# A change to a kernel

A Trainium2 kernel in raw Bass. Each change is traced through the code before it is run; then its result is given, and at the end why.

## The inputs

The reference program's inputs, by name, type and shape:

~~~text
L0_attn_hidden_states: float32 [1, 1024, 256]
L0_attn_ln1_w: float32 [256]
L0_attn_W_in: float32 [256, 770]
L0_attn_conv_w: float32 [4, 512]
L0_attn_conv_b: float32 [512]
L0_attn_dt_bias: float32 [2]
L0_attn_A_log: float32 [2]
L0_attn_D: float32 [2]
L0_attn_norm_w: float32 [256]
L0_attn_W_out: float32 [256, 256]
L0_attn_ln2_w: float32 [256]
L0_attn_w1: float32 [256, 1024]
L0_attn_w3: float32 [256, 1024]
L0_attn_w2: float32 [1024, 256]
L0_ffn_factors: float32 [8, 256, 256]
L0_ffn_bias: float32 [256]
L1_attn_W_Q: float32 [32, 256, 64]
L1_attn_W_K: float32 [8, 256, 64]
L1_attn_W_V: float32 [8, 256, 64]
L1_attn_W_O: float32 [8, 64, 256]
L1_ffn_gate_w: float32 [8, 256]
L1_ffn_w1: float32 [8, 704, 256]
L1_ffn_w3: float32 [8, 704, 256]
L1_ffn_w2: float32 [8, 256, 704]
~~~

## The kernel

This version passes the check below. Parts that the changes do not touch are left out, as marked.

~~~python
from contextlib import ExitStack
import numpy as np
import concourse.bass as bass
from concourse import mybir
F32 = mybir.dt.float32
F32R = mybir.dt.float32r
BF16 = mybir.dt.bfloat16
I32 = mybir.dt.int32
U32 = mybir.dt.uint32
ALU = mybir.AluOpType
ACT = mybir.ActivationFunctionType
AX_X = mybir.AxisListType.X
P = 128
T = 1024
TT = T // P
D = 256
KD = D // P
GT = 4
GROUPS = TT // GT
GW = GT * P
# ... lines 21 to 29 left out
DH = 64
QH = 32 // HEADS
QKV = HEADS * DH
QB = QKV // P
E = 8
I = 704
# ... lines 36 to 48 left out
def build(nc, x_in, small_in, const_in, w_in, w_out, f_w13, f_w2, factors, ffn_bias, wq, wk, wv, wo,
          gate, m_w1, m_w3, m_w2, m_w2t, out):
    slots_in = nc.dram_tensor("expert_in", [SLOT_TILES * P, SLOT_W], F32, kind="Internal").ap()
    with ExitStack() as ctx:
# ... lines 53 to 71 left out
        FAC_AT = -(-KD * N_IN // 8) * 8
        WQ_AT = FAC_AT + RANK * KD * D
        qkv_w = [view(overlay(name, below, 3 * KD * QKV), 0, 3, KD * QKV)
                 for name, below in (("qkv_w_hi", WQ_AT + KD * QKV), ("qkv_w_lo", FAC_AT + KD * D))]
        hT_lo = view(overlay("hT_lo", WQ_AT + QH * KD * QKV + KD * T, KD * T), 0, KD, T)
# ... lines 77 to 81 left out
        at = 0
        win_sb = view(early, at, KD, N_IN); at += FAC_AT
        fac_sb = view(early, at, RANK, KD * D); at += RANK * KD * D
        wq_sb = view(early, at, QH, KD * QKV); at += QH * KD * QKV
        zs = view(early, at, KD, T); kv_at = at; at += KD * T
        yg = view(early, at, KD, T); at += KD * T
        xpad = view(early, at, CONV_BLOCKS, T + TAPS - 1); ffn_a = [view(early, at, FB, GW)]
        at += CONV_BLOCKS * (T + TAPS - 1)
        cv = view(early, at, CONV_BLOCKS, T); ffn_a.append(view(early, at, FB, GW))
        at += CONV_BLOCKS * T
        assert at <= 2 * E * KD * I
        mixed_w = view(early, FAC_AT, KD, D)
        qkv_src = [early[:, c:c + KD * QKV] for c in (WQ_AT, kv_at, kv_at + KD * QKV)]
        ew1 = view(early, 0, E, KD * I)
        ew3 = view(early, E * KD * I, E, KD * I)
        at = 0
        fw13 = mid[:, at:at + 2 * KD * FF].rearrange("p (w k n) -> p w k n", w=2, k=KD); at += 2 * KD * FF
        fw2 = view(mid, at, FB, D); at += FB * D
        wout_sb = view(mid, at, KD, D); at += KD * D
        tok = view(mid, at, 2, 2 * P); at += 4 * P
        ddx = view(mid, at, 2, H_SSD * P); at += 4 * P
        ramp = view(mid, at, 2, H_SSD * P); at += 4 * P
        decays = view(mid, at, 2, 4 * P); at += 8 * P
        mt = view(mid, at, 2, H_SSD * P); at += 4 * P
        ce = view(mid, at, 2, H_SSD * P); at += 4 * P
        sq = view(mid, at, 2, H_SSD * P); at += 4 * P
        state = view(mid, at, 2, H_SSD, P); at += 2 * H_SSD * P
        assert at <= E * IB * D
        qT = view(mid, 0, QB, T)
        v_sb = view(mid, 2 * QB * T, TT, QKV)
# ... lines 112 to 116 left out
        at = 0
        xs = view(work, at, 2, SLOT_W); at += 2 * SLOT_W
        eg = view(work, at, 2, IH); at += I
        ea = view(work, at, 2, I); at += 2 * I
        eaT = view(work, at, 2, IB, P); at += 2 * IB * P
        ey = view(work, at, 2, D); at += 2 * D
        assert at <= 7 * 1024
# ... lines 124 to 136 left out
        mhalf = sb("mhalf", TT)
# ... lines 138 to 145 left out
        psums = sb("psums", TT * HEADS)
# ... lines 147 to 169 left out
        with nc.sbuf_tensor("rows", [P, 2 * TT * D + KD * T + TT * SLOT_W], F32) as rows_t:
# ... lines 171 to 174 left out
            hT = view(hT_t, 0, KD, T)
# ... lines 176 to 181 left out
        split_w = [[view(split_t, (w * 2 + part) * KD * I, KD, I) for part in range(2)] for w in range(2)]
        xsT_t = sb("xsT", 4 * D, F32R)
        xsT = [[view(xsT_t, (2 * part + b) * D, KD, P) for b in range(2)] for part in range(2)]
        ps = ctx.enter_context(nc.psum_tensor("ps", [P, 8, 512], F32))
        s_x = [sem(f"x_loaded{g}") for g in range(GROUPS)]
# ... lines 187 to 194 left out
        s_pool0 = sem("pool_constants")
        s_var, s_rstd, s_hh, s_tr, s_hT = (sem(n) for n in (
            "variance", "rstd", "normalised", "transposed", "feature_major"))
# ... lines 198 to 209 left out
        s_xr = sem("x_plus_residual")
        s_gu, s_sg, s_fa, s_fo, s_x1 = (sem(n) for n in (
            "ffn_gate_up", "ffn_silu", "ffn_act", "ffn_out", "x1"))
        s_fsum, s_wqsum = sem("factors_summed"), sem("wq_summed")
        s_xb, s_mx, s_x2 = sem("x_plus_bias"), sem("mixing"), sem("x2")
# ... lines 215 to 222 left out
        s_slots, s_scat, s_table, s_dest = sem("slots"), sem("scattered"), sem("tile_table"), sem("destinations")
        s_now, s_idle = sem("slot_tails_ready"), sem("pool_waited")
        s_xs = [sem(f"slot_tile_loaded{b}") for b in range(2)]
        s_ext, s_exT, s_eg, s_eu, s_esg, s_ea = (sem(n) for n in (
            "slot_tile_transposed", "slot_tile_T", "expert_gate", "expert_up", "expert_silu", "expert_act"))
        s_eat, s_eaa, s_ead, s_ey, s_eyc = (sem(n) for n in (
            "act_transposed", "act_T_scalar", "act_T_vector", "expert_y", "expert_y_copied"))
        s_eys = sem("expert_y_scattered")
        s_xhi, s_eid = sem("slot_tile_hi"), sem("tile_experts")
        s_hTlo, s_fwhi, s_fwlo = sem("feature_major_lo"), sem("ffn_w_hi"), sem("ffn_w_lo")
        s_pwhi, s_pwlo = sem("qkv_w_hi"), sem("qkv_w_lo")
        s_whi = [sem(f"expert_w{w}_hi") for w in (1, 3)]
        s_wlo = [sem(f"expert_w{w}_lo") for w in (1, 3)]
# ... lines 236 to 241 stand in the diff
        def scalar_fills(q):
            return sum(is_k(i) or i % 2 == 0 for i in range(q + 1))
        def vector_fills(q):
            return sum(is_k(i) or i % 2 == 1 for i in range(q + 1))
        def qv_dst(q):
            g, j = divmod(q, 12)
            if j < 4:
                return qT[:, j, g * GW:(g + 1) * GW], float(DH) ** -0.5
            return v_sb[:, g * GT + j - 8, :], 1.0
        def k_parts(q):
            g, j = divmod(q, 12)
            c = slice(g * GW, (g + 1) * GW)
            for h in range(2):
                half, other = slice(h * DH, (h + 1) * DH), slice((1 - h) * DH, (2 - h) * DH)
                n = 2 * (j - 4) + h
# ... lines 257 to 262 stand in the diff
        @block.sync
        def _(sp):
            xv = x_in.rearrange("(t p) d -> p t d", p=P)
            for g in range(GROUPS):
                sp.dma_start(x[:, g * GT:(g + 1) * GT, :], xv[:, g * GT:(g + 1) * GT, :]).then_inc(s_x[g], 16)
            sp.dma_start(win_sb, w_in.rearrange("(k p) n -> p k n", p=P)).then_inc(s_win, 16)
            sp.dma_start(wout_sb, w_out.rearrange("(k p) n -> p k n", p=P)).then_inc(s_mixw, 16)
            sp.dma_start(fac_sb, factors).then_inc(s_fac, 16)
            sp.dma_start(wq_sb, wq).then_inc(s_wq, 16)
            sp.dma_start(fw13, f_w13).then_inc(s_ffnw, 16)
            sp.dma_start(fw2, f_w2.rearrange("(f p) n -> p f n", p=P)).then_inc(s_ffnw, 16)
            sp.dma_start(bias_sb[:, :], ffn_bias).then_inc(s_gate, 16)
# ... lines 275 to 283 left out
            sp.wait_ge(s_x1, TT)
# ... lines 285 to 328 left out
        def _(pool):
            n_pool = [0]
            def link(ins):
                n_pool[0] += 1
                ins.then_inc(s_pool, 1)
                pool.wait_ge(s_pool, n_pool[0])
            nc.gpsimd.memset(mhalf[:, :], -0.5).then_inc(s_pool0, 1)
            nc.gpsimd.memset(xpad[:, :, 0:TAPS - 1], 0.0).then_inc(s_pool0, 1)
            pool.wait_ge(s_pool0, 2)
            nc.gpsimd.memset(pad[:, 0:D], 0.0)
            nc.gpsimd.memset(pad[:, D + 1:D + 2], -1.0)
            nc.gpsimd.memset(pad[:, D + 2:], 0.0)
            def by_head(a):
                return a.rearrange("p (h l) -> p h l", h=H_SSD)
# ... lines 343 to 349 stand in the diff
                    pool.wait_ge(s_var2, g + 1)
                    nc.gpsimd.tensor_tensor(rstd2[:, c], veps2[:, c], mhalf[:, c],
                                            ALU.pow).then_inc(s_rstd2, 1)
            for g in range(GROUPS):
                rstds(PH_MIX, g)
            pool.wait_ge(s_const, 16)
            nc.gpsimd.tensor_copy(pad[:, D:D + 1], cst[:, C_TOKEN + TT:C_TOKEN + TT + 1]).then_inc(s_pad, 1)
            pool.wait_ge(s_fac, 16)
            for r in range(1, RANK):
                link(nc.gpsimd.tensor_tensor(fac_sb[:, 0], fac_sb[:, 0], fac_sb[:, r], ALU.add))
            nc.gpsimd.tensor_scalar(fac_sb[:, 0], fac_sb[:, 0], float(1.0 / np.sqrt(RANK)), None,
                                    ALU.mult).then_inc(s_fsum, 1)
# ... lines 362 to 383 left out
            nc.gpsimd.tensor_tensor(rstd2[:, :], veps2[:, :], mhalf[:, :], ALU.pow).then_inc(s_yr, 1)
            for g in range(GROUPS):
                rstds(PH_FFN, g)
            for t in range(TT):
                pool.wait_ge(s_r2, t + 1)
                nc.gpsimd.tensor_tensor(x[:, t, :], x[:, t, :], xn[:, t, :], ALU.add).then_inc(s_xr, 1)
            pool.wait_ge(s_wq, 16)
            for r in range(1, QH):
                ins = nc.gpsimd.tensor_tensor(wq_sb[:, 0], wq_sb[:, 0], wq_sb[:, r], ALU.add)
                if r < QH - 1:
                    link(ins)
            ins.then_inc(s_wqsum, 1)
            pool.wait_ge(s_gate, 32)
# ... lines 397 to 405 stand in the diff
                if m >= HEADS // 2:
                    pool.wait_ge(s_sc, 2 * (m - HEADS // 2) + 2)
                for h in range(2):
                    half, other = slice(h * DH, (h + 1) * DH), slice((1 - h) * DH, (2 - h) * DH)
                    nc.gpsimd.tensor_copy(q_split[half, 2 * pair + h, :],
                                          qT[half, pair, i * P:(i + 1) * P]).then_inc(s_qhi, 1)
                pool.wait_ge(s_qhi, 2 * m + 2)
                for h in range(2):
                    half, other = slice(h * DH, (h + 1) * DH), slice((1 - h) * DH, (2 - h) * DH)
                    nc.gpsimd.tensor_tensor(q_split[other, 2 * pair + h, :], qT[half, pair, i * P:(i + 1) * P],
                                            q_split[half, 2 * pair + h, :].bitcast(F32), ALU.subtract).then_inc(s_qs, 1)
                    pool.wait_ge(s_qs, 2 * m + h + 1)
            pool.wait_ge(s_padded, (E + 1) * 16)
            pool.wait_ge(s_rstd, GROUPS * PH_MOE)
# ... lines 420 to 423 left out
            for i in range(TT + 2):
# ... lines 425 to 434 left out
                if 1 <= i <= TT:
                    t = i - 1
                    pool.wait_ge(s_var, GROUPS * PH_MOE + t + 1)
                    nc.gpsimd.tensor_tensor(rstd[:, t:t + 1], veps[:, t:t + 1], mhalf[:, t:t + 1],
                                            ALU.pow).then_inc(s_rstd, 1)
                    pool.wait_ge(s_rstd, GROUPS * PH_MOE + t + 1)
# ... lines 441 to 445 left out
            def return_rows(i, b, first=False):
# ... lines 447 to 450 left out
                nc.gpsimd.tensor_tensor(rstd2[:, 0:1], mhalf[:, 0:1], mhalf[:, 0:1], ALU.mult).then_inc(s_idle, 1)
                nc.gpsimd.indirect_dma_start(
                    out=out, out_offset=bass.IndirectOffsetOnAxis(ap=dest_now[:, b:b + 1], axis=0),
                    in_=ey[:, b], in_offset=None, compute_op=ALU.add).then_inc(s_eys, 16)
            pool.wait_ge(s_out, (TT + 1) * 16)
            return_rows(0, 0, first=True)
            return_rows(1, 1)
            with pool.Fori(1, LAST // 2) as j:
                for b in range(2):
                    return_rows(2 * j + b, b)
            return_rows(LAST, 0)
        @block.scalar
        def _(act):
            n_act = [0]
            def link(ins):
                n_act[0] += 1
# ... lines 467 to 473 stand in the diff
                        last = nc.scalar.copy(dst, ps[:, k, :])
                    else:
                        last = nc.scalar.activation(dst, ps[:, k, :], ACT.Copy,
                                                    scale=small[:, scale_col + k:scale_col + k + 1])
                last.then_inc(s_hT, 1)
# ... lines 479 to 486 stand in the diff
                g, fb = IN_FILLS[q]
                act.wait_ge(s_proj, q + 1)
                bank = ps[:, 2 + q % 4, :]
                if fb < 2:
                    last = nc.scalar.activation(zs[:, fb, g * GW:(g + 1) * GW], bank, ACT.Silu)
                else:
                    c = fb - 2
                    nc.scalar.copy(xpad[:, c, TAPS - 1 + g * GW:TAPS - 1 + (g + 1) * GW], bank)
                    last = nc.scalar.activation(
                        cv[:, c, g * GW:(g + 1) * GW], bank, ACT.Identity,
                        scale=small[:, C_CONVW + 4 * c + 3:C_CONVW + 4 * c + 4],
                        bias=small[:, C_CONVB + c:C_CONVB + c + 1])
# ... lines 499 to 539 left out
            for f in range(FB):
                c = slice(f * P, (f + 1) * P)
                nc.scalar.copy(fw13_split[0][:, :, c], w13[:, :, c]).then_inc(s_fwhi, 1)
            feature_major(PH_FFN, 0, C_LN2)
            for q in range(GROUPS * FB):
                if FB + 2 <= q < FB + 5:
                    if q == FB + 2:
                        act.wait_ge(s_wqsum, 1)
                        act.wait_ge(s_kv, 32)
                        act.wait_ge(s_fsum, 1)
                    nc.scalar.copy(qkv_w[0][:, q - FB - 2, :], qkv_src[q - FB - 2]).then_inc(s_pwhi, 1)
                if q == FB:
                    feature_major(PH_FFN, 1, C_LN2)
                act.wait_ge(s_gu, q + 1)
# ... lines 554 to 563 stand in the diff
                    act.wait_ge(s_qkv, q + 1)
                    for half, hi, hi_other, lo in k_parts(q):
                        nc.scalar.copy(hi, ps[half, 2 + q % 6, :])
                        last = nc.scalar.copy(hi_other, ps[half, 2 + q % 6, :])
                    last.then_inc(s_qa, 1)
                elif q % 2 == 0:
                    act.wait_ge(s_qkv, q + 1)
                    dst, scale = qv_dst(q)
                    nc.scalar.activation(dst, ps[:, 2 + q % 6, :], ACT.Copy, scale=scale).then_inc(s_qa, 1)
            def attend(u):
                i, n = divmod(u, HEADS)
                w = (i + 1) * P
                act.wait_ge(s_max, u + 1)
# ... lines 577 to 579 left out
                nc.scalar.activation(probs[u % 4][:, 0:w], src, ACT.Exp, bias=nmax[:, u:u + 1],
                                     accum_out=psums[:, u:u + 1]).then_inc(s_pr, 1)
# ... lines 582 to 620 left out
            def expert_y(i, b, first=False):
# ... lines 622 to 625 left out
                nc.scalar.activation(ey[:, b], ps[:, 6, 0:D], ACT.Copy, scale=w_now[:, b:b + 1]).then_inc(s_eyc, 1)
# ... lines 627 to 634 left out
            def next_weights(i, first=False):
# ... lines 636 to 643 left out
                nc.scalar.copy(idle_act[:, 0:1], mhalf[:, 0:1])
# ... lines 645 to 649 left out
            nc.scalar.copy(idle_act[:, 1:2], mhalf[:, 0:1])
# ... lines 651 to 673 left out
        def _(dve):
# ... lines 675 to 680 left out
            def variances(ph, src, g):
                for t in range(g * GT, (g + 1) * GT):
                    if ph == PH_FFN:
                        dve.wait_ge(s_r2, t + 1)
                    elif ph == PH_FAC:
                        dve.wait_ge(s_x1, t + 1)
                    elif ph == PH_ATT:
                        dve.wait_ge(s_x2, t + 1)
                    ins = V.bn_stats(stats[:, t, :], src[:, t, :])
                link(ins)
                for t in range(g * GT, (g + 1) * GT):
                    ins = V.bn_aggr(mv[:, t, :], stats[:, t, :])
                link(ins)
                c = slice(g * GT, (g + 1) * GT)
                if ph == PH_FFN:
                    link(V.tensor_tensor(veps2[:, c], mv[:, c, 0], mv[:, c, 0], ALU.mult))
                    V.scalar_tensor_tensor(veps[:, c], mv[:, c, 1], EPS, veps2[:, c], ALU.add,
                                           ALU.add).then_inc(s_var, 1)
# ... lines 699 to 708 stand in the diff
                    else:
                        V.tensor_scalar(hh[:, t, :], src[:, t, :], mv[:, t, 0:1], rstd[:, t:t + 1],
                                        ALU.subtract, ALU.mult).then_inc(s_hh, 1)
            for g in range(GROUPS):
                dve.wait_ge(s_x[g], 16)
                variances(PH_MIX, x, g)
            for g in range(GROUPS):
                c = slice(g * GT, (g + 1) * GT)
                dve.wait_ge(s_rstd, g + 1)
# ... lines 718 to 725 stand in the diff
                    V.tensor_scalar(hh[:, t, :], x[:, t, :], mv[:, t, 0:1], rstd2[:, t:t + 1],
                                    ALU.subtract, ALU.mult).then_inc(s_hh, 1)
            for t in range(TT):
                V.tensor_scalar(xn[:, t, :], x[:, t, :], mv[:, t, 0:1], rstd[:, t:t + 1],
                                ALU.subtract, ALU.mult)
            dve.wait_ge(s_const, 16)
            V.tensor_copy(ident_b[:, :], ident)
            for h in range(H_SSD):
                V.tensor_copy(neg_s[:, h * P:(h + 1) * P], cst[:, C_NEGS:C_NEGS + P])
            V.tensor_copy(neg_a[:, :], cst[:, C_NEGA:C_NEGA + P]).then_inc(s_cbf, 1)
            dve.wait_ge(s_small, 16)
            dve.wait_ge(s_mixw, 16)
            for k in range(KD):
# ... lines 739 to 743 left out
            link(V.tensor_tensor(dts[6], ps[:, 6, 64:64 + TT * H_SSD].rearrange("p (t h) -> p t h", h=H_SSD),
                                 row(C_DTB), ALU.add))
            V.scalar_tensor_tensor(dts_t[:, 48:64], dts_t[:, 96:112], -1.0, dts_t[:, 96:112], ALU.mult,
                                   ALU.min).then_inc(s_dtv, 1)
            def convolve(g):
                dve.wait_ge(s_evac, (g + 1) * CONV_BLOCKS)
                for k in range(TAPS - 1):
                    for c in range(CONV_BLOCKS):
# ... lines 752 to 754 left out
                        V.scalar_tensor_tensor(a, xpad[:, c, k + g * GW:k + (g + 1) * GW],
                                               small[:, C_CONVW + 4 * c + k:C_CONVW + 4 * c + k + 1], a,
                                               ALU.mult, ALU.add).then_inc(s_conv, 1)
            convolve(0)
            dve.wait_ge(s_dta, 1)
            V.tensor_scalar(dts[4], dts[3], 1.0, None, ALU.add).then_inc(s_dtv, 1)
            dve.wait_ge(s_dtv, 2)
            link(V.tensor_scalar(dts[7], dts[4], -1.0, None, ALU.add))
            link(V.tensor_scalar(dts[8], dts[7], 0.0, None, ALU.is_equal))
            link(V.tensor_tensor(dts[7], dts[7], dts[8], ALU.add))
# ... lines 765 to 767 left out
            link(V.tensor_tensor(dts[9], dts[9], dts[8], ALU.add))
            link(V.tensor_tensor(dts[9], dts[9], dts[3], ALU.mult))
            V.scalar_tensor_tensor(dts_t[:, 0:16], dts_t[:, 96:112], 0.0, dts_t[:, 144:160], ALU.max,
                                   ALU.add).then_inc(s_dtv, 1)
# ... lines 772 to 790 left out
            for c in range(TT):
                b = c % 2
                if c < TT - 1:
                    masked(c + 1)
                    dve.wait_ge(s_st, c + 1)
                    for h in range(H_SSD):
                        if c == 0:
                            last = V.tensor_copy(state[:, 1, h], ps[:, 5, h * P:(h + 1) * P])
                        else:
                            dve.wait_ge(s_state, c)
                            last = V.scalar_tensor_tensor(state[:, 1 - b, h], state[:, b, h], dec[:, 1, c, h:h + 1],
                                                          ps[:, 5, h * P:(h + 1) * P], ALU.mult, ALU.add)
                    last.then_inc(s_state, 1)
                dve.wait_ge(s_y, c + 1)
                for h in range(H_SSD):
                    ins = V.scalar_tensor_tensor(
                        yg[:, h, c * P:(c + 1) * P], cv[:, 0, c * P:(c + 1) * P], small[:, C_D + h:C_D + h + 1],
                        ps[:, 3 + b, h * P:(h + 1) * P], ALU.mult, ALU.add)
                link(ins)
                V.tensor_tensor(yg[:, :, c * P:(c + 1) * P], yg[:, :, c * P:(c + 1) * P],
                                zs[:, :, c * P:(c + 1) * P], ALU.mult).then_inc(s_yg, 1)
            dve.wait_ge(s_ss, TT)
            V.tensor_scalar(veps2[:, :], ps[:, 7, 0:TT], 1.0 / D, EPS, ALU.mult, ALU.add).then_inc(s_yv, 1)
            dve.wait_ge(s_yr, 1)
            def mixer_residual(g):
                for t in range(g * GT, (g + 1) * GT):
                    dve.wait_ge(s_mo, t + 1)
# ... lines 818 to 824 stand in the diff
                    if ph == PH_FFN:
                        last = V.scalar_tensor_tensor(hT_lo[:, k, c], ps[:, k, :], small[:, C_LN2 + k:C_LN2 + k + 1],
                                                      hi, ALU.mult, ALU.subtract)
                    else:
                        last = V.tensor_tensor(hT_lo[:, k, c], ps[:, k, :], hi, ALU.subtract)
                last.then_inc(s_hTlo, 1)
            def ffn_w_lo(f):
                dve.wait_ge(s_fwhi, f + 1)
                c = slice(f * P, (f + 1) * P)
                V.tensor_tensor(fw13_split[1][:, :, c], fw13.rearrange("p w k n -> p (w k) n")[:, :, c],
                                fw13_split[0][:, :, c].bitcast(F32), ALU.subtract).then_inc(s_fwlo, 1)
            def qkv_w_lo(j):
                dve.wait_ge(s_pwhi, j + 1)
                V.tensor_tensor(qkv_w[1][:, j, :], qkv_src[j], qkv_w[0][:, j, :].bitcast(F32),
                                ALU.subtract).then_inc(s_pwlo, 1)
            def swiglu(g):
                for f in range(FB):
                    if g == 1 and 3 <= f < 6:
                        qkv_w_lo(f - 3)
                    q = g * FB + f
                    dve.wait_ge(s_sg, q + 1)
                    V.tensor_tensor(ffn_a[g][:, f, :], sgate[q % 2], ps[:, 4 + q % 2, :],
# ... lines 847 to 857 stand in the diff
            normalise(PH_FFN, xn, 0)
            variances(PH_FFN, xn, 1)
            ffn_w_lo(0)
            feature_major_lo(PH_FFN, 0)
            ffn_w_lo(1)
# ... lines 863 to 883 stand in the diff
                    dve.wait_ge(s_qa, scalar_fills(q))
                    for half, hi, hi_other, lo in k_parts(q):
                        last = V.tensor_tensor(lo, ps[half, 2 + q % 6, :], hi.bitcast(F32), ALU.subtract)
                    last.then_inc(s_qd, 1)
                elif q % 2:
                    dve.wait_ge(s_qkv, q + 1)
                    dst, scale = qv_dst(q)
                    V.tensor_scalar(dst, ps[:, 2 + q % 6, :], scale, None, ALU.mult).then_inc(s_qd, 1)
            def row_max(u):
                w = (u // HEADS + 1) * P
                dve.wait_ge(s_sc, u + 1)
                src = ps[:, 2 * (u % 2):2 * (u % 2) + 2, :].rearrange("p a b -> p (a b)")[:, 0:w]
                V.tensor_reduce(nmax[:, u:u + 1], src, AX_X, ALU.max, negate=True).then_inc(s_max, 1)
            def normalised(u):
                w = (u // HEADS + 1) * P
                dve.wait_ge(s_pr, u + 1)
                V.reciprocal(pinv[:, u:u + 1], psums[:, u:u + 1]).then_inc(s_pinv, 1)
# ... lines 901 to 903 left out
            def add_attention(i):
                dve.wait_ge(s_ao, i + 1)
                V.tensor_tensor(x[:, i, :], x[:, i, :], ps[:, 6 + i % 2, 0:D], ALU.add).then_inc(s_x3, 1)
            iota_e = iota[:, 0:E].unsqueeze(1).broadcast_to([P, TOP, E])
            def route_variance(t):
# ... lines 909 to 911 left out
                V.tensor_scalar(veps[:, t:t + 1], mv[:, t, 1:2], EPS, None, ALU.add).then_inc(s_var, 1)
            def route_normalise(t):
                dve.wait_ge(s_rstd, GROUPS * PH_MOE + t + 1)
                V.tensor_scalar(hh[:, t, :], x[:, t, :], mv[:, t, 0:1], rstd[:, t:t + 1],
                                ALU.subtract, ALU.mult).then_inc(s_hh, 1)
# ... lines 917 to 920 left out
            def route_choice(t):
# ... lines 922 to 929 left out
                V.tensor_tensor(chosen[:, t, :], onehot[:, t, 0, :], onehot[:, t, 1, :],
                                ALU.add).then_inc(s_chosen, 1)
                V.tensor_copy(slot_rows[:, t, D:D + 1], cst[:, C_TOKEN + t:C_TOKEN + t + 1])
                V.tensor_copy(slot_rows[:, t, D + 1:D + 2], top_f[:, t, 0:1])
                link(V.tensor_tensor(rs[3][:, t:t + 1], top_v[:, t, 0:1], top_v[:, t, 1:2], ALU.add))
                link(V.reciprocal(rs[4][:, t:t + 1], rs[3][:, t:t + 1]))
                V.tensor_scalar(slot_rows[:, t, D + 2:], top_v[:, t, 0:TOP], rs[4][:, t:t + 1], None, ALU.mult)
            def route_slots(t):
                dve.wait_ge(s_cnt, t + 1)
                before = ps[:, 6 + t % 2, D + E:D + 2 * E]
                totals = ps[:, 6 + t % 2, D + 2 * E:D + 3 * E]
                V.tensor_tensor(rank_e[:, t, :], base_e[:, t, :], before, ALU.add)
                link(V.tensor_tensor(base_e[:, t + 1, :], base_e[:, t, :], totals, ALU.add))
                link(V.tensor_tensor(slot_e[:, t], onehot[:, t],
                                     rank_e[:, t, :].unsqueeze(1).broadcast_to([P, TOP, E]), ALU.mult))
                link(V.tensor_reduce(slot_f[:, t, :], slot_e[:, t], AX_X, ALU.add))
# ... lines 946 to 964 left out
            link(V.scalar_tensor_tensor(rs[9], iota[:, 0:E], -float(T), base_e[:, TT, :], ALU.mult, ALU.add))
            link(V.tensor_tensor(prob_e, rs[9].unsqueeze(2).broadcast_to([P, E, TT]),
                                 rs[8].unsqueeze(1).broadcast_to([P, E, TT]), ALU.is_gt))
            link(V.tensor_reduce(rs[9], prob_e, AX_X, ALU.add))
            link(V.tensor_tensor_scan(rs[8], cst[:, C_ONES:C_ONES + E], rs[9], 0.0, ALU.mult, ALU.add))
            link(V.tensor_tensor(ecmp, iota.unsqueeze(2).broadcast_to([P, 24, E]),
                                 rs[8].unsqueeze(1).broadcast_to([P, 24, E]), ALU.is_ge))
            link(V.tensor_reduce(eid_f, ecmp, AX_X, ALU.add))
            link(V.tensor_tensor(ecmp, ecmp, rs[9].unsqueeze(1).broadcast_to([P, 24, E]), ALU.mult))
            first_tile = bias_sb[:, 192:216]
            link(V.tensor_reduce(first_tile, ecmp, AX_X, ALU.add))
            V.tensor_scalar(eid[:, :], eid_f, float(E - 1), None, ALU.min).then_inc(s_eid, 1)
            link(V.scalar_tensor_tensor(first_tile, eid_f, float(TT), first_tile, ALU.mult, ALU.subtract))
            link(V.tensor_tensor(first_tile, first_tile, iota, ALU.add))
# ... lines 979 to 1001 left out
            def slot_tails(i, b, first=False):
# ... lines 1003 to 1007 left out
                V.tensor_tensor(w_now[:, b:b + 1], w_first[:, now], w_second[:, now], ALU.add).then_inc(s_now, 1)
# ... lines 1009 to 1029 left out
                    weights_lo(i + 2, w, e)
            body(0, 0, first=True)
            body(1, 1, first=True)
            with dve.Fori(1, LAST // 2 - 1) as j:
                for b in range(2):
                    body(2 * j + b, b)
            body(LAST - 2, 0)
            expert_aT(LAST - 1, 1)
            expert_act(LAST, 0)
            slot_tails(LAST - 1, 1)
            expert_aT(LAST, 0)
            slot_tails(LAST, 0)
        @block.tensor
# ... lines 1043 to 1055 stand in the diff
                last.then_inc(s_tr, 1)
            pe.wait_ge(s_ident, 16)
            transposes(PH_MIX, 0)
            transposes(PH_MIX, 1)
            pe.wait_ge(s_const, 16)
            pe.wait_ge(s_win, 16)
            for q, (g, fb) in enumerate(IN_FILLS):
                if q < 2 * CONV_BLOCKS and q % CONV_BLOCKS == 0:
                    pe.wait_ge(s_hT, g + 1)
                if q == CONV_BLOCKS:
                    for t in range(TT):
                        for k in range(KD):
                            last = mm(ps[:, 6, 64 + H_SSD * t:64 + H_SSD * (t + 1)], hT[:, k, t * P:(t + 1) * P],
# ... lines 1069 to 1072 left out
                for k in range(KD):
                    last = mm(ps[:, 2 + q % 4, :], win_sb[:, k, fb * P:(fb + 1) * P],
                              hT[:, k, g * GW:(g + 1) * GW], start=(k == 0), stop=(k == KD - 1))
# ... lines 1076 to 1078 left out
            mm(ps[:, 6, 0:16], gt_m, da, start=True, stop=True)
            mm(ps[:, 6, 16:32], ones, da, start=True, stop=True).then_inc(s_decp, 1)
            def front(c):
                cols = slice(c * P, (c + 1) * P)
# ... lines 1083 to 1085 left out
                if c in (0, GT):
                    pe.wait_ge(s_xbc, (c // GT + 1) * CONV_BLOCKS)
# ... lines 1088 to 1096 left out
                mm(ps[:, 2, 0:2 * P], gt_m, rmp, start=True, stop=False)
                mm(ps[:, 2, 0:2 * P], ident_b[:, :], neg_s[:, :], start=False, stop=True)
                mm(ps[:, 2, 2 * P:4 * P], ones, rmp, start=True, stop=True).then_inc(s_front_seg, 1)
                if c >= 1:
                    pe.wait_ge(s_mt, c)
                mm(ps[:, 1, 0:2 * P], cv[:, 1, cols], cv[:, 2:4, cols], start=True, stop=True).then_inc(s_front_g, 1)
            def back(c):
# ... lines 1104 to 1106 left out
                if c < TT - 1:
                    pe.wait_ge(s_ddx, c + 1)
                    mm(ps[:, 5, 0:2 * P], tok[:, b, P:2 * P], ddx[:, b], start=True, stop=True).then_inc(s_st, 1)
# ... lines 1110 to 1112 left out
                last = mm(ps[:, 3 + b, 0:2 * P], tok[:, b, 0:P], mt[:, b], start=True, stop=(c == 0))
                if c:
                    pe.wait_ge(s_ce, c)
                    for h in range(H_SSD):
                        last = mm(ps[:, 3 + b, h * P:(h + 1) * P], state[:, b, h], ce[:, b, h * P:(h + 1) * P],
                                  start=False, stop=(h == 1))
                last.then_inc(s_y, 1)
            def square_sum(c):
                pe.wait_ge(s_sq, c + 1)
                for h in range(H_SSD):
                    last = mm(ps[:, 7, c:c + 1], sq[:, c % 2, h * P:(h + 1) * P], ones[:, 0:1],
# ... lines 1124 to 1126 left out
            for c in range(TT):
                if c < TT - 1:
                    front(c + 1)
                back(c)
                if c:
                    square_sum(c - 1)
            square_sum(TT - 1)
            pe.wait_ge(s_wn, KD)
            for t in range(TT):
                if t >= 2:
                    pe.wait_ge(s_r2, t - 1)
                for k in range(KD):
                    last = mm(ps[:, 5 + t % 2, 0:D], yg[:, k, t * P:(t + 1) * P], wout_sb[:, k, :],
# ... lines 1140 to 1164 stand in the diff
                    for f in range(FB):
# ... lines 1166 to 1209 stand in the diff
            def scores(u):
                i, n = divmod(u, HEADS)
                half = slice(64 * (n % 2), 64 * (n % 2) + 64)
                if u >= 2:
                    pe.wait_ge(s_pr, u - 1)
                pe.wait_ge(s_qs, 2 * (u // 2) + 2)
                for a in range(i // 4 + 1):
                    w = min((i + 1) * P - a * 512, 512)
                    mm(ps[:, 2 * (u % 2) + a, 0:w], q_split[:, n, :], k_hi[:, n, a * 512:a * 512 + w],
                       start=True, stop=False)
                    mm(ps[:, 2 * (u % 2) + a, 0:w], q_split[half, n, :], k_lo[half, n // 2, a * 512:a * 512 + w],
                       start=False, stop=(a < i // 4))
                c = (i % 4) * P
                mm(ps[:, 2 * (u % 2) + i // 4, c:c + P], ident_b[:, :], neg_a[:, :],
# ... lines 1224 to 1233 left out
            def attended(m):
# ... lines 1235 to 1238 left out
                for j in range(i + 1):
                    for h in range(2):
                        n = 2 * pair + h
                        last = mm(ps[h * DH:(h + 1) * DH, 6 + i % 2, pair * P:(pair + 1) * P],
# ... lines 1243 to 1245 left out
            def attention_out(i):
                pe.wait_ge(s_zT, i + 1)
                for c in range(QB):
                    last = mm(ps[:, 6 + i % 2, 0:D], zT[:, c, :], wo_sb[:, c, :], start=(c == 0), stop=(c == QB - 1))
                last.then_inc(s_ao, 1)
            pe.wait_ge(s_wo, 16)
            def route_transposed(i):
                pe.wait_ge(s_hh, TT * PH_MOE + i + 1)
# ... lines 1254 to 1256 left out
            def route_logits(i):
                pe.wait_ge(s_rTc, i + 1)
                for k in range(KD):
                    last = mm(ps[:, 6 + i % 2, D:D + E], routed_T[:, i % 2, k * P:(k + 1) * P], gate_sb[:, k, :],
                              start=(k == 0), stop=(k == KD - 1))
                last.then_inc(s_lg, 1)
            def route_counts(i):
                pe.wait_ge(s_chosen, i + 1)
                mm(ps[:, 6 + i % 2, D + E:D + 2 * E], lt_m, chosen[:, i, :], start=True, stop=True)
                mm(ps[:, 6 + i % 2, D + 2 * E:D + 3 * E], ones, chosen[:, i, :], start=True, stop=True).then_inc(s_cnt, 1)
# ... lines 1267 to 1287 left out
            def expert_up(i, b):
                pe.wait_ge(s_exT, i + 1)
                for w, done in enumerate((s_eg, s_eu)):
                    pe.wait_ge(s_wlo[w], i + 1)
                    for a in range(2):
                        for k in range(KD):
                            for px, pw in PARTS:
                                last = mm(ps[:, 2 * w + a, 0:IH], xsT[px][b][:, k, :],
                                          split_w[w][pw][:, k, a * IH:(a + 1) * IH],
                                          start=(k == 0 and px == pw), stop=(k == KD - 1 and px == 1))
                    last.then_inc(done, 1)
# ... lines 1299 to 1305 left out
            def expert_down(i, b, first=False):
# ... lines 1307 to 1312 left out
                for c in range(IB):
                    w = min(P, I - c * P)
                    last = mm(ps[:, 6, 0:D], eaT[0:w, b, c, :], we[0:w, c, :], start=(c == 0), stop=(c == IB - 1))
# ... lines 1316 to 1353 left out
def kernel(**inputs):
# ... lines 1355 to 1367 left out
    heads_q = a["L1_attn_W_Q"].reshape(HEADS, QH, KD, P, DH).transpose(3, 1, 2, 0, 4).reshape(P, QH, KD * QKV)
    def heads(w):
        return w.reshape(HEADS, KD, P, DH).transpose(2, 1, 0, 3).reshape(P, KD, QKV)
# ... lines 1371 to 1374 left out
    data = {
# ... lines 1376 to 1387 left out
        "wo": a["L1_attn_W_O"].reshape(QKV, D),
# ... lines 1389 to 1404 left out
~~~

## The check

Each version is built for the chip and then run in the instruction-level simulator with its race detector on. The run must end, and the outputs must be finite and agree with the reference within bounds. A version can fail by a data race, a semaphore race, a deadlock, NaN or inf, wrong values, a read of memory that it has not written, or a refusal by the build. The simulator fills memory that was never written with NaN and refuses most reads of bytes that still belong to an earlier tile. The race detector takes semaphore waits and drains, with what follows from them, as order. Queue order serves between TensorE's matmuls and transposes, except in the row-tile case below; on another engine it does not order a compute instruction's write after an earlier compute instruction's read, whatever the distance. It also counts as data races, when nothing orders them, two engines on one PSUM bank and 32-partition quadrant, reads included; two matmuls from different row tiles of one tiling mode into one bank and quadrant; and two Pool instructions in which different Q7 cores both read or both write the same 16 partitions, the cores being counted from each operand's start partition. A wait on an engine's compute instruction covers its earlier compute instructions. Most reads of SBUF or PSUM bytes last written under another tensor's name are refused, padding included.

## Change 1, to the kernel above

~~~diff
--- before.py
+++ after.py
@@ -236,6 +236,7 @@
         s_out = sem("residual_stored")
         s_dve, s_act, s_pool = sem("vector_chain"), sem("scalar_chain"), sem("pool_chain")
         FILLS = GROUPS * 12
+        W_PARTS = ((0, 0), (1, 0), (0, 1))
         PARTS = ((0, 0), (0, 1), (1, 0))
         def is_k(q):
             return 4 <= q % 12 < 8
@@ -257,6 +258,12 @@
                 yield half, k_hi[half, n, c], k_hi[other, n, c], k_lo[half, j - 4, c]
         block = ctx.enter_context(nc.Block())
         PH_MIX, PH_FFN, PH_FAC, PH_ATT, PH_MOE = range(5)
+        NORMS = [(PH_MIX, 0), (PH_MIX, 1), (PH_FFN, 0), (PH_FFN, 1), (PH_FAC, 0), (PH_ATT, 0), (PH_FAC, 1), (PH_ATT, 1)]
+        def norms_to(ph, g):
+            return NORMS.index((ph, g)) + 1
+        def mixing_bank(t):
+            at = (t % 2) * D
+            return ps[:, 2 + t // 2 if t < GT else (t - GT) // 2, at:at + D]
         IN_FILLS = [(g, fb) for g in range(GROUPS) for fb in range(2, 6)] + [(g, fb) for g in range(GROUPS)
                                                                             for fb in range(2)]
         LAST = TILES_MAX - 1
@@ -343,7 +350,7 @@
             def along(a):
                 return a.unsqueeze(2).broadcast_to([P, H_SSD, P])
             def rstds(ph, g):
-                pool.wait_ge(s_var, GROUPS * ph + g + 1)
+                pool.wait_ge(s_var, norms_to(ph, g))
                 c = slice(g * GT, (g + 1) * GT)
                 nc.gpsimd.tensor_tensor(rstd[:, c], veps[:, c], mhalf[:, c], ALU.pow).then_inc(s_rstd, 1)
                 if ph == PH_MIX:
@@ -397,9 +404,8 @@
             for g in range(GROUPS):
                 rstds(PH_FAC, g)
                 for t in range(g * GT, (g + 1) * GT):
-                    pool.wait_ge(s_hh, TT * PH_FAC + t + 1)
+                    pool.wait_ge(s_hh, GT * (norms_to(PH_FAC, g) - 1) + t % GT + 1)
                     nc.gpsimd.tensor_tensor(x[:, t, :], x[:, t, :], bias_sb[:, :], ALU.add).then_inc(s_xb, 1)
-            for g in range(GROUPS):
                 rstds(PH_ATT, g)
             def split_queries(m):
                 i, pair = divmod(m, HEADS // 2)
@@ -467,7 +473,7 @@
                 ins.then_inc(s_act, 1)
                 act.wait_ge(s_act, n_act[0])
             def feature_major(ph, g, scale_col=None):
-                act.wait_ge(s_tr, GROUPS * ph + g + 1)
+                act.wait_ge(s_tr, norms_to(ph, g))
                 for k in range(KD):
                     dst = (hT_hi if ph in (PH_FFN, PH_ATT) else hT)[:, k, g * GW:(g + 1) * GW]
                     if scale_col is None:
@@ -479,8 +485,9 @@
             act.dma_start(cst[:, 0:P], const_in[:, 0:P]).then_inc(s_ident, 16)
             act.dma_start(small[:, :], small_in).then_inc(s_small, 16)
             act.dma_start(cst[:, P:], const_in[:, P:]).then_inc(s_const, 16)
+            act.wait_ge(s_pool0, 2)
+            nc.scalar.activation(psums[:, 0:1], mhalf[:, 0:1], ACT.Copy)
             act.wait_ge(s_small, 16)
-            act.wait_ge(s_pool0, 2)
             feature_major(PH_MIX, 0, C_LN1)
             feature_major(PH_MIX, 1, C_LN1)
             def projected(q):
@@ -554,10 +561,11 @@
                 if q >= 2:
                     act.wait_ge(s_fa, q - 1)
                 nc.scalar.activation(sgate[q % 2], ps[:, 2 + q % 2, :], ACT.Silu).then_inc(s_sg, 1)
-            for g in range(GROUPS):
-                feature_major(PH_FAC, g)
+            feature_major(PH_FAC, 0)
             feature_major(PH_ATT, 0)
             for q in range(FILLS):
+                if q == 1:
+                    feature_major(PH_FAC, 1)
                 if q == 10:
                     feature_major(PH_ATT, 1)
                 if is_k(q):
@@ -699,10 +707,10 @@
                 else:
                     V.tensor_scalar(veps[:, c], mv[:, c, 1], EPS, None, ALU.add).then_inc(s_var, 1)
             def normalise(ph, src, g):
-                dve.wait_ge(s_rstd, GROUPS * ph + g + 1)
+                dve.wait_ge(s_rstd, norms_to(ph, g))
                 for t in range(g * GT, (g + 1) * GT):
                     if ph > 0:
-                        dve.wait_ge(s_tr, GROUPS * (ph - 1) + g + 1)
+                        dve.wait_ge(s_tr, norms_to(ph - 1, g))
                     if ph == PH_FFN:
                         V.tensor_scalar(hh[:, t, :], src[:, t, :], rstd[:, t:t + 1], None,
                                         ALU.mult).then_inc(s_hh, 1)
@@ -718,8 +726,6 @@
                 link(V.tensor_tensor(veps2[:, c], rstd[:, c], rstd[:, c], ALU.mult))
                 link(V.tensor_tensor(veps2[:, c], veps2[:, c], mv[:, c, 1], ALU.mult))
                 V.tensor_scalar(veps2[:, c], veps2[:, c], EPS, None, ALU.add).then_inc(s_var2, 1)
-            for g in range(GROUPS):
-                c = slice(g * GT, (g + 1) * GT)
                 dve.wait_ge(s_rstd2, g + 1)
                 link(V.tensor_tensor(rstd2[:, c], rstd2[:, c], rstd[:, c], ALU.mult))
                 for t in range(g * GT, (g + 1) * GT):
@@ -818,7 +824,7 @@
                     V.scalar_tensor_tensor(xn[:, t, :], ps[:, 5 + t % 2, 0:D], rstd2[:, t:t + 1], xn[:, t, :],
                                            ALU.mult, ALU.add).then_inc(s_r2, 1)
             def feature_major_lo(ph, g):
-                dve.wait_ge(s_hT, GROUPS * ph + g + 1)
+                dve.wait_ge(s_hT, norms_to(ph, g))
                 c = slice(g * GW, (g + 1) * GW)
                 for k in range(KD):
                     hi = hT_hi[:, k, c].bitcast(F32)
@@ -847,11 +853,16 @@
                                     ALU.mult).then_inc(s_fa, 1)
                     if g == 0 and f + 2 < FB:
                         ffn_w_lo(f + 2)
-            def residual(g, ready, base, done):
-                for t in range(g * GT, (g + 1) * GT):
-                    dve.wait_ge(ready, t + 1)
-                    dve.wait_ge(base, t + 1)
-                    V.tensor_tensor(x[:, t, :], x[:, t, :], ps[:, 6 + t % 2, 0:D], ALU.add).then_inc(done, 1)
+            def ffn_residual(tiles):
+                for t in tiles:
+                    dve.wait_ge(s_fo, t + 1)
+                    dve.wait_ge(s_xr, t + 1)
+                    V.tensor_tensor(x[:, t, :], x[:, t, :], ps[:, 6 + t % 2, 0:D], ALU.add).then_inc(s_x1, 1)
+            def mixing_residual(tiles):
+                for t in tiles:
+                    dve.wait_ge(s_mx, t + 1)
+                    dve.wait_ge(s_xb, t + 1)
+                    V.tensor_tensor(x[:, t, :], x[:, t, :], mixing_bank(t), ALU.add).then_inc(s_x2, 1)
             mixer_residual(0)
             variances(PH_FFN, xn, 0)
             mixer_residual(1)
@@ -863,21 +874,25 @@
             normalise(PH_FFN, xn, 1)
             swiglu(0)
             feature_major_lo(PH_FFN, 1)
-            residual(0, s_fo, s_xr, s_x1)
+            ffn_residual(range(GT))
             variances(PH_FAC, x, 0)
             normalise(PH_FAC, x, 0)
             swiglu(1)
-            residual(1, s_fo, s_xr, s_x1)
+            ffn_residual(range(GT, TT - 2))
+            mixing_residual(range(GT))
+            variances(PH_ATT, x, 0)
+            ffn_residual(range(TT - 2, TT - 1))
+            normalise(PH_ATT, x, 0)
+            ffn_residual(range(TT - 1, TT))
             variances(PH_FAC, x, 1)
+            feature_major_lo(PH_ATT, 0)
             normalise(PH_FAC, x, 1)
-            residual(0, s_mx, s_xb, s_x2)
-            variances(PH_ATT, x, 0)
-            normalise(PH_ATT, x, 0)
-            residual(1, s_mx, s_xb, s_x2)
-            feature_major_lo(PH_ATT, 0)
-            variances(PH_ATT, x, 1)
-            normalise(PH_ATT, x, 1)
             for q in range(FILLS):
+                if q == 5:
+                    mixing_residual(range(GT, TT))
+                    variances(PH_ATT, x, 1)
+                if q == 7:
+                    normalise(PH_ATT, x, 1)
                 if q == 9:
                     feature_major_lo(PH_ATT, 1)
                 if is_k(q):
@@ -1043,13 +1058,14 @@
         def _(pe):
             mm = nc.tensor.matmul
             def transposes(ph, g):
-                if ph or g:
-                    pe.wait_ge(s_hT, GROUPS * ph + g)
-                lo_before = {PH_MIX: 0, PH_FFN: g, PH_FAC: GROUPS, PH_ATT: GROUPS + g}[ph]
+                before = norms_to(ph, g) - 1
+                if before:
+                    pe.wait_ge(s_hT, before)
+                lo_before = sum(p in (PH_FFN, PH_ATT) for p, _ in NORMS[:before])
                 if lo_before:
                     pe.wait_ge(s_hTlo, lo_before)
                 for t in range(g * GT, (g + 1) * GT):
-                    pe.wait_ge(s_hh, TT * ph + t + 1)
+                    pe.wait_ge(s_hh, GT * before + t % GT + 1)
                     for k in range(KD):
                         last = nc.tensor.transpose(ps[:, k, (t % GT) * P:(t % GT + 1) * P],
                                                    hh[:, t, k * P:(k + 1) * P], ident)
@@ -1140,25 +1156,37 @@
                               start=(k == 0), stop=(k == KD - 1))
                 last.then_inc(s_mo, 1)
             transposes(PH_FFN, 0)
+            def mixing(g):
+                pe.wait_ge(s_fsum, 1)
+                pe.wait_ge(s_hT, norms_to(PH_FAC, g))
+                for t in range(g * GT, (g + 1) * GT):
+                    for k in range(KD):
+                        last = mm(mixing_bank(t), hT[:, k, t * P:(t + 1) * P], mixed_w[:, k, :],
+                                  start=(k == 0), stop=(k == KD - 1))
+                    last.then_inc(s_mx, 1)
             pe.wait_ge(s_ffnw, 32)
             pe.wait_ge(s_r2, TT)
             for g in range(GROUPS):
-                pe.wait_ge(s_hTlo, g + 1)
+                pe.wait_ge(s_hT, norms_to(PH_FFN, g))
                 for f in range(FB):
                     q = g * FB + f
                     if q >= 2:
                         pe.wait_ge(s_fa, q - 1)
                     pe.wait_ge(s_fwlo, f + 1)
                     for w in range(2):
-                        for k in range(KD):
-                            for pw, ph in PARTS:
+                        for part, (pw, ph) in enumerate(W_PARTS):
+                            if f == 0 and ph:
+                                pe.wait_ge(s_hTlo, g + 1)
+                            for k in range(KD):
                                 last = mm(ps[:, 2 + 2 * w + q % 2, :],
                                           fw13_split[pw][:, w * KD + k, f * P:(f + 1) * P],
                                           hT_split[ph][:, k, g * GW:(g + 1) * GW],
-                                          start=(k == 0 and ph == pw), stop=(k == KD - 1 and pw == 1))
+                                          start=(part == 0 and k == 0), stop=(part == 2 and k == KD - 1))
                     last.then_inc(s_gu, 1)
                 transposes(*((PH_FFN, 1) if g == 0 else (PH_FAC, 0)))
                 for t in range(g * GT, (g + 1) * GT):
+                    if t == TT - 2:
+                        mixing(0)
                     if t >= 2:
                         pe.wait_ge(s_x1, t - 1)
                     pe.wait_ge(s_fa, (g + 1) * FB)
@@ -1166,44 +1194,41 @@
                         last = mm(ps[:, 6 + t % 2, 0:D], ffn_a[g][:, f, (t % GT) * P:(t % GT + 1) * P],
                                   fw2[:, f, :], start=(f == 0), stop=(f == FB - 1))
                     last.then_inc(s_fo, 1)
-            pe.wait_ge(s_fsum, 1)
-            for t in range(TT):
-                if t == GT:
-                    transposes(PH_FAC, 1)
-                if t % GT == 0:
-                    pe.wait_ge(s_hT, GROUPS * PH_FAC + t // GT + 1)
-                pe.wait_ge(*((s_x1, TT - 1 + t) if t < 2 else (s_x2, t - 1)))
-                for k in range(KD):
-                    last = mm(ps[:, 6 + t % 2, 0:D], hT[:, k, t * P:(t + 1) * P], mixed_w[:, k, :],
-                              start=(k == 0), stop=(k == KD - 1))
-                last.then_inc(s_mx, 1)
             transposes(PH_ATT, 0)
             pe.wait_ge(s_pwlo, 3)
             for q in range(GROUPS * 12):
                 g, j = divmod(q, 12)
+                if q == 1:
+                    transposes(PH_FAC, 1)
+                if q == 4:
+                    mixing(1)
                 if q == 9:
                     transposes(PH_ATT, 1)
                 if j == 0:
-                    pe.wait_ge(s_hTlo, GROUPS + g + 1)
+                    pe.wait_ge(s_hT, norms_to(PH_ATT, g))
+                if q == 0:
+                    pe.wait_ge(s_x2, GT)
                 if q == 4:
-                    pe.wait_ge(s_x2, TT)
+                    pe.wait_ge(s_x1, TT)
                 if q >= 6:
                     if is_k(q - 6) or q % 2:
                         pe.wait_ge(s_qd, vector_fills(q - 6))
                     else:
                         pe.wait_ge(s_qa, scalar_fills(q - 6))
                 bank = ps[:, 2 + q % 6, :]
-                for k in range(KD):
-                    for pw, ph in PARTS:
+                for part, (pw, ph) in enumerate(W_PARTS):
+                    if j == 0 and ph:
+                        pe.wait_ge(s_hTlo, GROUPS + g + 1)
+                    for k in range(KD):
+                        ends = dict(start=(part == 0 and k == 0), stop=(part == 2 and k == KD - 1))
                         if j < 8:
                             at = k * QKV + (j % 4) * P
                             last = mm(bank, qkv_w[pw][:, j // 4, at:at + P], hT_split[ph][:, k, g * GW:(g + 1) * GW],
-                                      start=(k == 0 and ph == pw), stop=(k == KD - 1 and pw == 1))
+                                      **ends)
                         else:
                             t = g * GT + j - 8
                             last = mm(bank, hT_split[ph][:, k, t * P:(t + 1) * P],
-                                      qkv_w[pw][:, 2, k * QKV:(k + 1) * QKV],
-                                      start=(k == 0 and ph == pw), stop=(k == KD - 1 and pw == 1))
+                                      qkv_w[pw][:, 2, k * QKV:(k + 1) * QKV], **ends)
                 last.then_inc(s_qkv, 1)
             pe.wait_ge(s_qa, scalar_fills(FILLS - 1))
             pe.wait_ge(s_qd, vector_fills(FILLS - 1))
~~~

### Trace

1. Hunks in order.
- `W_PARTS`: new order of the split matmul parts.
- `NORMS`, `norms_to`: counts MIX 1,2; FFN 3,4; FAC0 5; ATT0 6; FAC1 7; ATT1 8. `mixing_bank`: t=0,1 bank 2; t=2,3 bank 3; t=4,5 bank 0; t=6,7 bank 1.
- Pool: `rstds` waits `s_var` by `norms_to`; new `s_hh` count; `rstds(PH_ATT, g)` joins the FAC loop.
- Scalar: `s_tr` count; new write of `psums[:, 0:1]` from `mhalf`; `feature_major(PH_FAC, 1)` moves to q == 1.
- Vector: `s_rstd`, `s_tr`, `s_hT` counts; two MIX loops fused; `residual` split in two; sequence reordered.
- Tensor: `transposes` counts; new `mixing`; FFN and QKV part order; `s_hTlo` waits moved; old mixing loop removed; `s_x2 >= TT` at q == 4 becomes `s_x2 >= GT` at q == 0 and `s_x1 >= TT` at q == 4.

2. Do all engines follow `NORMS`? Vector runs variances and normalise as FAC0, ATT0, FAC1, ATT1. Pool runs `rstds` in that order. Tensor transposes FAC0 in the g=1 trip, then ATT0, FAC1 at q=1, ATT1 at q=9. Scalar evacuates FAC0, ATT0, FAC1 (q=1), ATT1 (q=10). `s_hh` for FAC1, t=4: 4·6+0+1 = 25, after 24 earlier increments; Pool and Tensor both use it. `lo_before`: FAC0 2, ATT0 2, FAC1 3, ATT1 3, matching `feature_major_lo` FFN0, FFN1, ATT0. Totals stay 8 and 32, so the MOE counts hold.

3. The added Scalar copy. `mhalf` is set by Pool's memset, and `act.wait_ge(s_pool0, 2)` stands directly before the read. `psums[:, 0:1]` is next written by `accum_out` in `attend(0)`. Scalar's `s_hT` increments cover the earlier copy; Tensor waits on them, and `s_sc`, then `s_max`, return the order to Scalar. Ordered.

4. Fused MIX loop. Vector g=0 increments `s_var2` to 1 and waits `s_rstd2 >= 1`. Pool's `rstds(PH_MIX, 0)` waits `s_var2 >= 1` and increments `s_rstd2`; `rstds(PH_MIX, 1)` needs `s_var >= 2`, already issued. Vector g=1 then waits `s_rstd >= 2`. The groups touch disjoint columns `c`. No cycle.

5. `mixing(0)` writes banks 2 and 3 at t == 6. Their last readers are Scalar's Silu on `ps[:, 2 + q % 2, :]`. At t=4 Tensor waited `s_fa >= 2·FB`, and each Vector increment followed `dve.wait_ge(s_sg, q + 1)`, so the Silu reads are done. `hT` group 0 is covered by `s_hT >= 5`.

6. Who reads banks 2 and 3 while `mixing(0)` still writes? Tensor increments `s_mx` after each tile: `last.then_inc(s_mx, 1)` sits inside the t loop. Tile 0 writes `ps[:, 2, 0:256]`, `s_mx` = 1. Tile 1 writes `ps[:, 2, 256:512]`, all 128 partitions, and no wait stands between tile 0 and it inside `mixing`. Vector, in `mixing_residual`, t=0: `dve.wait_ge(s_mx, 1)`, `dve.wait_ge(s_xb, 1)`, then reads `mixing_bank(0)` = `ps[:, 2, 0:256]`. Does anything place this read after tile 1's matmuls?
- `s_xb >= 1` comes from Pool after `s_hh >= 17`, Vector's normalise of FAC0; it says nothing of Tensor's mixing.
- The preceding Vector call is `ffn_residual(range(GT, TT - 2))`, t=4,5, waiting at most `s_fo >= 6`. That increment is on the t=5 down projection, issued before `mixing(0)`.
- The wait `s_mx >= 1` covers tile 0 and earlier matmuls only.

Does anything hold tile 1's matmuls until after the read? Tensor's waits are `s_fsum >= 1` and `s_hT >= 5`; the old loop's `(s_x2, t - 1)` wait left with it, and that loop alternated banks 6 and 7, so tile t+1 never shared a bank with the tile being read. The Vector read of bank 2 and the Tensor write of bank 2 are unordered. The Trainium skill, "PSUM — Partial Sum Buffer", states that two engines on one bank and quadrant collide even at disjoint columns, and that guards must go by bank. This is a bank conflict under the check's rule. It repeats for t=2 against tile 3 in bank 3 (`s_mx >= 3` only). Tiles 1 and 3 are clean on the read side.

7. Does a deadlock come earlier or instead? Tensor t=6 needs `s_x1 >= 5` (Vector t=4), t=7 needs 6; both given before `mixing_residual`. That needs `s_xb` 1..4, which Pool gives after `s_hh` 17..20. `variances(PH_ATT, 0)` gives `s_var` 6, Pool `s_rstd` 6; normalise waits `s_tr >= 5`, done. Tensor transposes ATT0 (`s_hT >= 5`, `s_hh` 21..24), Scalar gives `s_hT` 6, Vector `feature_major_lo(PH_ATT, 0)` gives `s_hTlo` 3 for q=0's third part. FAC1: normalise waits `s_tr >= norms_to(FFN,1)` = 4, Tensor transposes at q=1, Scalar after its q=0 copy gives `s_hT` 7, `mixing(1)` at q=4 proceeds. Vector at q=5 has passed q=1, 3 and the q=4 K fill (`s_qa`), which needs Tensor's q=4, issued after `mixing(1)`. Normalise ATT1 at q=7 gives `s_hh` 29..32 for q=9. Tensor q=9 waits `s_hTlo >= 3` only; Vector at q=9 waits `s_hT >= 8`, Scalar gives it at q=10 after `s_tr` 8, and Scalar's q=8 needs only Tensor's q=8. Tensor q=11 waits on Vector's q=5 fill; q=12 needs `s_hTlo` 4. Every wait is met.

8. `mixing(1)` on banks 0 and 1. Earlier readers: Scalar's FAC1 evacuation (`s_hT >= 7`) and Vector's lo of ATT0 (`s_hTlo >= 3`, waited at q=0). Vector's reads at q == 5 follow `s_qa >= scalar_fills(4)`, whose Scalar step waited `s_qkv >= 5`, after all of `mixing(1)`; here the pair t=4,5 is closed transitively. The later `transposes(PH_ATT, 1)` waits `s_hh` 29, issued by Vector after those reads. This half holds, which leaves group 0 without such a chain.

9. QKV banks. q=0,1 reuse banks 2,3 after `s_x2 >= GT`; q=4,5 reuse banks 6,7 after `s_x1 >= TT`. Both match the last readers. In `W_PARTS`, `start` is on the first matmul and `stop` on the last; parts 0 and 1 read `hT_split[0]` under the new `s_hT` wait, part 2 waits `s_hTlo`. The definition of `hT_split` is left out. `mixed_w` at `FAC_AT` spans `KD * D`, below `qkv_w_lo` at `FAC_AT + KD * D`; `hT_lo` overlays `yg`, dead by then.

10. Weighing. Counts, waits and accumulation flags agree, and no cycle forms. One fault stands on printed lines: `mixing_bank` puts tiles 0,1 in bank 2 and tiles 2,3 in bank 3, while `mixing_residual` waits only `s_mx >= t + 1`. The missing order holds on every schedule, and it is met at the first mixing read, before any value is compared. The forecast is a data race, reported as a PSUM bank conflict between Vector's read of `ps[:, 2, 0:256]` and Tensor's write of `ps[:, 2, 256:512]`.

Verdict before the run: it fails with a data race (chance of passing: 7 in 100).

### Result

The version failed with a data race.

~~~text
PsumBankConflict: PSUM bank conflict (core 0): DVE READ(ps) and the earlier PE WRITE(ps) both use PSUM bank 2, partitions 0-31, and nothing orders them: the earlier instruction is PE instruction #435 and engine DVE is only synchronized with PE instructions through #433.
Prior Instruction I-4055 :  PE Matmult out=[dt.float32@ps_set+1280:[[4096, 128], [1, 256]]] in=[dt.float32@early_set+1800:[[22528, 128], [1, 256]], dt.float32@rows_set+5248:[[8224, 128], [1, 128]]] start_tensor_calc=False stop_tensor_calc=True tile_size=(128, 128) tile_position=(0, 0)  update:S[mixing]++1
Current Instruction I-2188 : DVE TensorTensor wait:S[x_plus_bias]>=1 out=[dt.float32@rows_set:[[8224, 128], [1, 256]]] in=[dt.float32@rows_set:[[8224, 128], [1, 256]], dt.float32@ps_set+1024:[[4096, 128], [1, 256]]] op=AluOpType.add  update:S[x2]++1
~~~

## Trying a fix

Step 6 found this: PE #435 closes tile 1's pair, writing `ps_set+1280`, bank 2 column 256; DVE's first mixing read, at `ps_set+1024`, is synchronized only through #433, tile 0. `mixing_residual` must count both tiles of a bank; its one wait also serves banks 3, 0 and 1.

~~~diff
--- before.py
+++ after.py
@@ -861,5 +861,5 @@
             def mixing_residual(tiles):
                 for t in tiles:
-                    dve.wait_ge(s_mx, t + 1)
+                    dve.wait_ge(s_mx, t + 2 - t % 2)
                     dve.wait_ge(s_xb, t + 1)
                     V.tensor_tensor(x[:, t, :], x[:, t, :], mixing_bank(t), ALU.add).then_inc(s_x2, 1)
~~~

The wait becomes 2, 2, 4, 4, 6, 6, 8, 8, so each read follows both tiles of its bank. `mixing(0)` and `mixing(1)` issue all four tiles without waiting for Vector in between, so no cycle is added and the highest count is `TT`. The next writers already wait on `s_x2` or on `s_hh` after these reads. What remains is a second fault hidden behind the first, such as an overlay on left-out lines meeting the new order. Chance of passing: 86 in 100.

The patched version passed the check.

The run, made in the simulator and not on a chip, confirms that waiting for both tiles of a bank removes the conflict. The patch cures the fault and keeps the new schedule. It gives up reading tile 0 or 2 while the next tile fills the same bank, an overlap the bank rule forbids. The higher count was needed for banks 2 and 3 only: step 8 shows that the reads of banks 0 and 1 were already ordered after all of `mixing(1)`.

## Why change 1 failed

The deciding rule is stated by the check and by the Trainium skill, "PSUM — Partial Sum Buffer": two engines must not use one bank and quadrant at once, even at disjoint columns. Before the change the mixing loop alternated banks 6 and 7 and, from t=2, had Tensor wait `(s_x2, t - 1)`. On a chip (not run) an overlap would raise `PSUM_COLLISION` and can give the reader wrong data, by the same page.

The trace in hindsight. Steps 6 and 8 decided it: group 0 lacked the order that group 1 already had through the fill at q=4. The bank 3 repeat (t=2 against tile 3) was not reached by the failing run; the patched version's wait of 4 covers it too. Step 3 rested partly on the `s_sc` increment, and step 9 on `hT_split` and the `overlay` helper that places `hT_lo`, all left out. The patched version, which differs in one line, met no fault there and no deadlock in the simulator, as step 7 expected.

To carry over. When a change packs two tiles into column halves of one PSUM bank, check that each read by another engine is ordered after the other tile's matmuls on the same quadrants, by the reader's own count or by another chain of waits as in group 1, or that those matmuls wait for the read.
